# A change to a kernel

A Trainium2 kernel in raw Bass. Each change is traced through the code before it is run; then its result is given, and at the end why.

## The inputs

From the reference program:

~~~python
kernel_name = 'mk_decoder_preln_d1_seqx_r8_14fb7f'
~~~

The reference program's inputs, by name, type and shape:

~~~text
x: float32 [8, 128, 256]
ctx_2048: float32 [8, 128, 256]
mask_Bx1x2048_fk1: float32 [8, 1, 256]
L0_attn_w_qkv: float32 [768, 256]
L0_attn_w_out: float32 [256, 256]
L0_attn_w_c1: float32 [64, 256]
L0_attn_w_c2: float32 [1, 64]
L0_xattn_Wq: float32 [128, 128]
L0_xattn_bq: float32 [128]
L0_xattn_Wk: float32 [128, 128]
L0_xattn_bk: float32 [128]
L0_xattn_Wv: float32 [128, 128]
L0_xattn_bv: float32 [128]
L0_ffn_expert_bias: float32 [8]
L0_ffn_gate_w: float32 [8, 256]
L0_ffn_w1: float32 [8, 128, 256]
L0_ffn_w2: float32 [8, 256, 128]
L0_ffn_w3: float32 [8, 128, 256]
L0_ffn_sw1: float32 [128, 256]
L0_ffn_sw2: float32 [256, 128]
L0_ffn_sw3: float32 [128, 256]
~~~

## The kernel

This version passes the check below. Parts that the changes do not touch are left out, as marked.

~~~python
from contextlib import ExitStack
import concourse.bass as bass
from concourse import mybir
import numpy as np
F32 = mybir.dt.float32
BF16 = mybir.dt.bfloat16
ALU = mybir.AluOpType
ACT = mybir.ActivationFunctionType
AX = mybir.AxisListType
P = 128
B, D = 8, 256
PAIRS = B // 2
H = 16
HD1, HD2 = D // H, P // H
E = 8
KT = D // P
# ... lines 17 to 19 left out
EPS = 1e-5
SLOTS = 6
HOLDS = ((slice(0, 3), slice(3, 6, 2), slice(4, 5)),
         (slice(2, 5), slice(1, 6, 4), slice(0, 1)))
MASK_ROW, MASK_ROWS = SLOTS * HD2, 12
# ... lines 25 to 33 stand in the diff
        engine.wait_ge(sem, count)
class Chain:
    def __init__(self, engine, sem, links):
        self.engine, self.sem, self.links = engine, sem, links
    def start(self, turn):
        self.base, self.n = turn * self.links, 0
    def link(self, instruction):
        instruction.then_inc(self.sem, 1)
        self.n += 1
        self.engine.wait_ge(self.sem, self.base + self.n)
    def end(self):
        assert self.n == self.links, self.n
def decoder(nc, x, ctx_in, mask, wqkv, wout, wq, wk, wv, bq, bk, bv, ebias, gate, w13, w2,
            cos, sin, keep_qk, keep_kq, ident, lower, out):
    with ExitStack() as stack:
# ... lines 49 to 52 left out
        ps = stack.enter_context(nc.psum_tensor("ps", [P, 8, 512], F32))
# ... lines 54 to 58 left out
        ebias_sb = sb("ebias_sb", [P, E])
        gate_sb = sb("gate_sb", [P, KT, E])
        w13_sb = sb("w13_sb", [P, E + 1, KT, 2, P])
        w2_sb = sb("w2_sb", [P, E + 1, D])
# ... lines 63 to 72 left out
        x2 = sb("x2", [P, 2, D])
        xn1 = sb("xn1", [P, 2, D])
        xn2 = sb("xn2", [P, 2, D])
        xn3 = xn1
        xn1T = sb("xn1T", [P, KT, D])
        xn3T = xn1T
        stats = sb("stats", [P, 2, 6])
        moments = sb("moments", [P, 2, 2])
        settled = sb("settled", [P, 1])
        var_eps = sb("var_eps", [P, 2, 1])
# ... lines 83 to 114 left out
        ez = sb("ez", [P, 2, E])
        den = sb("den", [P, 2, E])
        score = sb("score", [P, 2, E])
        biased = sb("biased", [P, 2, E])
        above = sb("above", [P, 2, E, E])
        equal = sb("equal", [P, 2, E, E])
        rank = sb("rank", [P, 2, E])
        gates = sb("gates", [P, 2, E])
        g_bc = sb("g_bc", [P, E, D])
        mrow_q = g_bc[0:B, 0:6, :].bitcast(BF16).rearrange("b e (u t) -> b (e u) t", u=2)
        mrow_k = prob[0:B, 4:7, :].bitcast(BF16).rearrange("b e (u t) -> b (e u) t", u=4)
        u13 = sb("u13", [P, 2, 2, D])
        m_all, m_pen, m_r = u13[0:B, 0, 0], u13[0:B, 0, 1], u13[0:B, 1]
        th = sb("th", [P, 2, D])
        wu = sb("wu", [P, 2, D])
        hT = sb("hT", [P, 2, D])
# ... lines 131 to 136 left out
        d_mrow = nc.dram_tensor("d_mrow", [2, B, MASK_ROWS, D], BF16).ap()
# ... lines 138 to 152 left out
        var_ready = [sem(f"var_ready{n}") for n in range(3)]
# ... lines 154 to 213 left out
        o2_sb = sem("o2_sb")
        o2_st = sem("o2_st")
# ... lines 216 to 218 left out
        x2_ready = sem("x2_ready")
        ln3_chain = sem("ln3_chain")
        xn3_ready = sem("xn3_ready")
        xT3_ps = sem("xT3_ps")
        xT3_sb = sem("xT3_sb")
# ... lines 224 to 229 left out
        up = sem("up")
        u_ready = sem("u_ready")
        th_ready = sem("th_ready")
        wu_ready = sem("wu_ready")
        h_ready = sem("h_ready")
        down = sem("down")
        x3_ready = sem("x3_ready")
        out_st = sem("out_st")
# ... lines 238 to 241 left out
        def _(sp):
# ... lines 243 to 252 left out
            def self_part(j, c):
                sp.wait_ge((high1, mid1, parts1_ready)[c], j + 1)
                for n in range(2):
                    slots = HOLDS[n][c]
                    k = len(range(*slots.indices(SLOTS)))
                    sp.dma_start(d_stack1[n, slots].rearrange("c p t s -> p c (t s)"),
                                 parts1[:, c, n:n + 1, :].broadcast_to([P, k, 2 * D])).then_inc(parts1_st, 16)
# ... lines 260 to 276 left out
            def self_out_load(j, a):
                cols = slice(P * a, P * (a + 1))
                sp.wait_ge(o1_st[a], 16 * (j + 1))
                for k in range(KT):
                    half = d_o1[8 * k:8 * k + 8, :, cols]
                    sp.dma_start(o1d[:, k, cols], half[:, 0:HD1, :]).then_inc(o1_ld[a], 16)
                    sp.dma_start(o1s[:, k, cols], half[:, HD1:2 * HD1, :]).then_inc(o1_ld[a], 16)
# ... lines 284 to 288 left out
            def cross_stacks(i):
                for c, done in enumerate((high2, mid2, parts2_ready)):
                    sp.wait_ge(done, i + 1)
                    for n in range(2):
                        slots = HOLDS[n][c]
                        k = len(range(*slots.indices(SLOTS)))
                        sp.dma_start(d_stack2[n, slots].rearrange("c p a t -> p c (a t)"),
                                     parts2[:, c, n:n + 1].rearrange("p n a t -> p n (a t)")
                                     .broadcast_to([P, k, 2 * D])).then_inc(parts2_st, 16)
# ... lines 298 to 303 left out
            def cross_mask_rows(i):
                for a in range(2):
                    for n in range(2):
                        rows = d_mrow[n, bass.ds(2 * i + a, 1)].rearrange("a r (o t) -> (a r) o t", o=1)
                        sp.dma_start(stack2[a][n][MASK_ROW:MASK_ROW + MASK_ROWS],
                                     rows.broadcast_to([MASK_ROWS, H, D])).then_inc(stack2_ld[a], 16)
# ... lines 310 to 316 left out
            def cross_out(i, a):
                sp.wait_ge(o2_sb, 2 * i + a + 1)
                sp.dma_start(d_o2[a].rearrange("(g q) r t -> (q r) g t", q=4), o2[:]).then_inc(o2_st, 16)
                sp.wait_ge(o2_st, 16 * (2 * i + a + 1))
                sp.dma_start(o2d[:, a, :], d_o2[a, :, 0:HD2, :]).then_inc(o2_ld[a], 16)
                sp.dma_start(o2s[:, a, :], d_o2[a, :, HD2:2 * HD2, :]).then_inc(o2_ld[a], 16)
            def body(i, has_self, has_experts):
# ... lines 324 to 345 left out
                cross_out(i, 0)
                if has_self:
                    self_max(i + 1)
                cross_out(i, 1)
                if has_self:
                    self_out(i + 1)
                if has_self:
                    sp.wait_ge(x2_ready, 2 * i + 2)
                    load_masks(i + 1)
# ... lines 355 to 360 stand in the diff
                cols = slice(D * n, D * (n + 1))
                sp.dma_start(wqkv_sb[:, :, cols], wqkv[:, cols].rearrange("(k p) n -> p k n", p=P)
                             ).then_inc(ld_qkv[n], 16)
            sp.dma_start(w13_sb[:], w13).then_inc(ld_rest, 16)
            sp.dma_start(w2_sb[:], w2).then_inc(ld_rest, 16)
# ... lines 366 to 376 left out
            sp.wait_ge(mrow_st, 32)
            sp.wait_ge(fills2, 8)
            body(0, True, False)
# ... lines 380 to 387 stand in the diff
                pe.wait_ge(xn1_ready, j + 1)
                for k in range(KT):
                    for a in range(2):
                        mm = pe.transpose(ps[:, F0, D * k + P * a:D * k + P * (a + 1)],
                                          xn1[:, a, P * k:P * (k + 1)], id_f[:])
                mm.then_inc(xT1_ps, 1)
            def self_project(j, n):
# ... lines 395 to 397 left out
                for t in range(2):
                    for k in range(KT):
                        mm = pe.matmul(ps[:, (F1, F0)[n], D * t:D * (t + 1)],
                                       wqkv_sb[:, k, D * n + P * t:D * n + P * (t + 1)], xn1T[:, k, :],
                                       start=(k == 0), stop=(k == KT - 1))
                mm.then_inc(proj1, 1)
            def self_project_v(j):
# ... lines 405 to 407 left out
                for a in range(2):
                    for k in range(KT):
                        mm = pe.matmul(ps[:, F1, D * a:D * (a + 1)], xn1T[:, k, P * a:P * (a + 1)],
                                       wqkv_sb[:, k, 2 * D:3 * D], start=(k == 0), stop=(k == KT - 1))
                mm.then_inc(proj1, 1)
            def self_max_scores(j, chunks):
                for c in chunks:
# ... lines 415 to 422 left out
                    bank = ps[:, (F0, F1)[c % 2], :]
                    pe.matmul(bank, id_b[:], keep_sb[:, 0].rearrange("p g s -> p (g s)"), start=True, stop=False,
                              skip_group_check=True)
                    for n in range(4):
                        cols = slice(P * a, P * (a + 1))
                        mm = pe.matmul(bank[:, P * n:P * (n + 1)], stack1[0][0:A_ROWS, h0 + n, cols],
                                       stack1[1][0:A_ROWS, h0 + n, cols], start=False, stop=(n == 3),
                                       skip_group_check=True)
                    mm.then_inc(sa1, 1)
            def self_turn_max(j):
                pe.wait_ge(mparts1_ready, j + 1)
                mT = ps[:, F0, :].bitcast(BF16)
                for a in range(2):
                    mm = pe.transpose(mT[:, P * a:P * (a + 1)], mparts1[:, a], id_b[:])
                mm.then_inc(mT1_ps, 1)
            def self_exp_scores(j, c):
# ... lines 439 to 444 left out
                bank = ps[:, SELF_BANKS[c % 4], :]
                pe.matmul(bank, id_b[:], keep_sb[:, 1].rearrange("p g s -> p (g s)"), start=True, stop=False,
                          skip_group_check=True)
                for n in range(4):
                    cols = slice(P * a, P * (a + 1))
                    mm = pe.matmul(bank[:, P * n:P * (n + 1)], stack1[1][0:B_ROWS, h0 + n, cols],
                                   stack1[0][0:B_ROWS, h0 + n, cols], start=False, stop=(n == 3),
                                   skip_group_check=True)
                mm.then_inc(sb1, 1)
            def self_values(j, c):
# ... lines 455 to 458 left out
                for n in range(4):
                    mm = pe.matmul(ps[32 * n:32 * n + 32, F1, P * g:P * (g + 1)], v1[:, a, 4 * g + n, :],
                                   prob[:, c, P * n:P * (n + 1)], start=True, stop=True)
                mm.then_inc(pv1, 1)
# ... lines 463 to 467 left out
            def self_project_out(j, a):
                pe.wait_ge(attn_ready, 2 * j + a + 1)
                for k in range(KT):
                    mm = pe.matmul(ps[:, F0, D * a:D * (a + 1)], attnT[:, k, P * a:P * (a + 1)],
                                   wout_sb[:, k, :], start=(k == 0), stop=(k == KT - 1))
                mm.then_inc(oproj, 1)
            def cross_project_context(i):
# ... lines 475 to 479 left out
                for n in range(4):
                    mm = pe.matmul(ps[:, B0, P * n:P * (n + 1)], ctx_sb[:, n // 2, P * (n % 2):P * (n % 2 + 1)],
                                   wx_sb[:, 2, :], start=True, stop=True)
                mm.then_inc(ctx_proj, 1)
            def cross_project(i):
                pe.wait_ge(xn2_ready, i + 1)
                for a in range(2):
                    mm = pe.matmul(ps[:, A0 + a, 0:D], wx_sb[:, 0, :], xn2[:, a, :], start=True, stop=True)
                mm.then_inc(q2_proj, 1)
            def cross_max_scores(i, a, chunks):
                for c in chunks:
# ... lines 491 to 499 left out
                    for n in range(2):
                        h = 2 * (c % 8) + n
                        mm = pe.matmul(ps[:, A_BANKS[a][c % len(A_BANKS[a])], D * n:D * (n + 1)],
                                       stack2[a][0][0:A_ROWS, h, P * (c // 8):P * (c // 8 + 1)],
                                       stack2[a][1][0:A_ROWS, h, :], start=True, stop=True)
                    mm.then_inc(sa2, 1)
            def cross_turn_max(i, a):
# ... lines 507 to 510 left out
                for t in range(2):
                    mm = pe.transpose(mT[:, P * t:P * (t + 1)], mparts2[:, a, t], id_b[:])
                mm.then_inc(mT2_ps, 1)
            def cross_exp_scores(i, a, h0):
                if h0 == 0:
                    pe.wait_ge(mrow2_ld[a], 16 * (i + 1))
                for h in (h0, h0 + 1):
# ... lines 518 to 520 left out
                    for t in range(2):
                        mm = pe.matmul(ps[:, B0 + h % 2, D * t:D * (t + 1)],
                                       stack2[a][1][0:B_ROWS, h, P * t:P * (t + 1)],
                                       stack2[a][0][0:B_ROWS, h, :], start=True, stop=True)
                    mm.then_inc(sb2, 1)
            def cross_values(i, a, g, t):
# ... lines 527 to 534 left out
                for n in range(4):
                    h = 4 * g + n
                    mm = pe.matmul(ps[32 * n:32 * n + 32, PV + g // 2, D * (g % 2):D * (g % 2 + 1)],
                                   v2[:, 2 * a + t, h, :], prob[:, h % 8, D * t:D * (t + 1)],
                                   start=(t == 0), stop=(t == 1))
                if t == 1:
                    mm.then_inc(pv2g, 1)
            def cross_half(i, scores, values, t):
                if scores is not None:
# ... lines 544 to 599 stand in the diff
                if has_experts:
                    experts_rest(i - 1)
                if has_self:
                    pe.wait_ge(x1_ready, i + 1)
                    self_turn(j)
                if has_experts:
                    pe.wait_ge(x3_ready, i)
                for step in range(3):
                    if has_experts:
                        cross_max_scores(i, 0, range(4 * step, 4 * step + 4))
                    if has_self:
# ... lines 611 to 635 left out
                if has_self:
                    self_max_scores(j, range(7, 8))
                cross_half(i, None, (1, 0), 1)
                for g in (2, 3):
                    for t in range(2):
                        cross_half(i, (1, g), (1, g - 1), t)
                        if has_self and (g, t) == (2, 0):
                            self_turn_max(j)
                for t in range(2):
                    cross_half(i, None, (1, 3), t)
                if has_self:
# ... lines 647 to 659 stand in the diff
                self_project(0, n)
            self_project_v(0)
            pe.wait_ge(consts, 2)
# ... lines 663 to 669 left out
            for a in range(2):
                self_project_out(0, a)
            body(0, True, False)
# ... lines 673 to 679 stand in the diff
                act.wait_ge(xT1_ps, j + 1)
                act.copy(xn1T[:].rearrange("p k s -> p (k s)"), ps[:, F0, :]).then_inc(xT1_sb, 1)
            def self_split(j):
                act.wait_ge(rope_done, 2 * j + 2)
                act.copy(parts1[:, 0], qk1[:]).then_inc(high1, 1)
# ... lines 685 to 687 left out
                act.copy(v1[:, :, :, 0:HD1], ps[:, F1, :].rearrange("p (a h d) -> p a h d", a=2, h=H)
                         ).then_inc(v1_ready, 1)
                act.wait_ge(rest1_ready, j + 1)
                act.copy(parts1[:, 1], qk1[:]).then_inc(mid1, 1)
            def self_turn_max(j):
                act.wait_ge(mT1_ps, j + 1)
                act.copy(mT1[:], ps[0:3 * H, F0, :].bitcast(BF16)[:, 0:D]).then_inc(mT1_sb, 1)
            def self_exponential(j, c):
# ... lines 696 to 701 left out
                act.activation(prob[:, c, :], ps[:, SELF_BANKS[c % 4], :], ACT.Exp,
                               scale=float(HD1) ** -0.5).then_inc(exp1, 1)
# ... lines 704 to 708 left out
            def turn_max(i, a):
                act.wait_ge(mT2_ps, 2 * i + a + 1)
                act.copy(mT2[:, a, :], ps[0:3 * H, (PV, A0)[a], :].bitcast(BF16)[:, 0:D]).then_inc(mT2_sb, 1)
            def exponentials(i, a, heads):
                for h in heads:
# ... lines 714 to 719 left out
                    act.activation(prob[:, h % 8, :], ps[:, B0 + h % 2, :], ACT.Exp).then_inc(exp2, 1)
            def cross_out(i, a):
                act.wait_ge(pv2g, 8 * i + 4 * a + 4)
                wait(act, o2_st, 16 * (2 * i + a))
                act.copy(o2[:].rearrange("p g s -> p (g s)"), ps[:, PV:PV + 2, :].rearrange("p b n -> p (b n)")
                         ).then_inc(o2_sb, 1)
            def cross_high(i):
                act.wait_ge(qk2_done, 2 * i + 2)
                for a in range(2):
                    ins = act.copy(parts2[:, 0, :, a], qk2[:, a])
                ins.then_inc(high2, 1)
            def cross_mid(i):
                act.wait_ge(rest2_ready, i + 1)
# ... lines 733 to 759 stand in the diff
                act.copy(x2[:], x1[:]).then_inc(x2_based, 1)
            def body(i, has_self, has_experts):
                j, f = i + 1, i - 1
                if has_experts:
                    experts_gates(f, 1)
                cross_high(i)
                if has_experts:
                    tanh_up(f, 1)
                    experts_gates(f, 2)
                cross_mid(i)
                if has_experts:
                    experts_rest(f, 2)
# ... lines 772 to 780 left out
                cross_out(i, 0)
                exponentials(i, 1, range(4, 10))
                if has_self:
                    self_turn_max(j)
                exponentials(i, 1, range(10, 16))
                cross_out(i, 1)
                if has_self:
                    for c in range(8):
                        self_exponential(j, c)
# ... lines 790 to 799 stand in the diff
            act.dma_start(keep_f[:, 1, :], keep_kq).then_inc(ld_keep, 16)
            act.dma_start(m_all[:], mask.rearrange("b o t -> b (o t)")).then_inc(mall_ld, 16)
            self_tokens(0)
# ... lines 803 to 806 left out
            act.dma_start(bv_sb[:], bv.broadcast_to([P, P])).then_inc(ld_rest, 16)
            act.dma_start(ebias_sb[:], ebias.broadcast_to([P, E])).then_inc(ld_rest, 16)
            act.dma_start(gate_sb[:], gate.rearrange("(k p) n -> p k n", p=P)).then_inc(ld_rest, 16)
            act.dma_start(lower_sb[:].rearrange("p e f -> p (e f)"), lower.broadcast_to([P, E * E])).then_inc(ld_rest, 16)
# ... lines 811 to 815 left out
                    self_out(0, 0)
            self_out(0, 1)
            body(0, True, False)
# ... lines 819 to 826 stand in the diff
            def inverse_deviation(which, turn):
                pool.wait_ge(var_ready[which], turn + 1)
                nc.gpsimd.tensor_tensor(rstd[:], var_eps[:], minus_half[:], ALU.pow).then_inc(rstd_ready[which], 1)
            def self_parts(j):
                for n in range(2):
                    pool.wait_ge(rope_read, 2 * j + n + 1)
                    part = swapped[:, n, :].rearrange("p (g s) -> p g s", g=4)
                    nc.gpsimd.tensor_tensor(part, part, sin_sb[:].rearrange("p (o s) -> p o s", o=1)
                                            .broadcast_to([P, 4, P]), ALU.mult).then_inc(sin_done, 1)
# ... lines 836 to 841 left out
            def cross_mask_values(i):
                pool.wait_ge(v2t_ready, i + 1)
                pool.wait_ge(mbc_ld, 48 * (i + 1))
                wait(pool, pv2g, 8 * i)
                for n in range(4):
                    keep = m_col[:, n // 2, n % 2:n % 2 + 1].rearrange("p (o u) -> p o u", o=1)
# ... lines 848 to 859 stand in the diff
                inverse_deviation(1, i)
                if has_experts:
                    expert_product(f, 0)
                    expert_product(f, 1)
                cross_mask_values(i)
                if has_experts:
                    for n in range(2, NORM_AT + 1):
                        expert_product(f, n)
                if has_self:
                    inverse_deviation(0, j)
                if has_experts:
                    for n in range(NORM_AT + 1, E + 1):
# ... lines 872 to 893 left out
            body(0, True, False)
            with pool.Fori(1, PAIRS - 1) as i:
# ... lines 896 to 919 stand in the diff
                chain.end()
            mrow = Chain(dve, mrow_chain, 11)
            def mask_rows():
# ... lines 923 to 925 left out
                mrow.link(v.tensor_scalar(m_pen[:], m_all[:], -1.0, 1.0, ALU.mult, ALU.add))
                mrow.link(v.tensor_scalar(m_pen[:], m_pen[:], -NEG, None, ALU.mult))
                for n, src in enumerate((m_pen, m_all)):
                    part = [mrow_q[:, 3 * n + c, :] for c in range(3)]
                    mrow.link(v.tensor_copy(part[0], src[:]))
# ... lines 931 to 939 left out
                for c in range(3):
                    src = mrow_q[:, c:c + 1, :]
                    ins = v.tensor_copy(mrow_k[:, 3 + 3 * c:6 + 3 * c, :], src.broadcast_to([B, 3, D]))
                assert mrow.n == 10
                ins.then_inc(mrow_chain, 1)
            mp1 = Chain(dve, mp1_chain, 3)
            mp2 = Chain(dve, mp2_chain, 3)
            def max_parts(chain, turn, top, rest, parts, ready):
# ... lines 948 to 952 left out
                v.tensor_tensor(parts[:, :, 2, :], rest, parts[:, :, 1, :], ALU.subtract).then_inc(ready, 1)
# ... lines 954 to 965 left out
            def self_rope_sum(j, n):
                dve.wait_ge(rope_read, 2 * j + n + 1)
                dve.wait_ge(sin_done, 2 * j + n + 1)
                v.tensor_tensor(qk1[:, n, :], qk1[:, n, :], swapped[:, n, :], ALU.add).then_inc(rope_done, 1)
            def self_max(j):
                for c in range(8):
                    a, h0 = c // 4, 4 * (c % 4)
                    dve.wait_ge(sa1, 8 * j + c + 1)
                    v.tensor_reduce(max1[:, a, h0:h0 + 4], ps[:, (F0, F1)[c % 2], :].rearrange("p (g s) -> p g s", g=4),
                                    AX.X, ALU.max).then_inc(max1_done, 1)
                dve.wait_ge(max1_done, 8 * (j + 1))
                max_parts(mp1, j, max1[:], mrest1[:], mparts1, mparts1_ready)
            def self_normalise(j, a):
                cols = slice(P * a, P * (a + 1))
                dve.wait_ge(o1_ld[a], 64 * (j + 1))
                v.reciprocal(o1s[:, :, cols], o1s[:, :, cols]).then_inc(o1_inverse, 1)
                dve.wait_ge(o1_inverse, 2 * j + a + 1)
                v.tensor_tensor(attnT[:, :, cols], o1d[:, :, cols], o1s[:, :, cols], ALU.mult).then_inc(attn_ready, 1)
            def self_residual(j):
                dve.wait_ge(oproj, 2 * j + 2)
                wait(dve, x2_based, j)
                v.tensor_tensor(x1[:].rearrange("p a d -> p (a d)"), ps[:, F0, :],
                                x_in[:].rearrange("p a d -> p (a d)"), ALU.add).then_inc(x1_ready, 1)
# ... lines 989 to 993 left out
            def cross_bias(i):
                dve.wait_ge(mbc_ld, 48 * (i + 1))
                v.tensor_scalar(m_bcs[:], m_bc[:], float(HD2) ** -0.5, None, ALU.mult).then_inc(mbcs_ready, 1)
# ... lines 997 to 999 left out
                for a in range(2):
                    v.scalar_tensor_tensor(qk2[:, a, 0, :], ps[:, A0 + a, 0:D], bqk_sb[:, 0:1], m_bcs[:, a, :],
                                           ALU.add, ALU.mult)
                    v.scalar_tensor_tensor(qk2[:, a, 1, :], ps[:, A0 + a, D:2 * D], bqk_sb[:, 1:2], m_bc[:, a, :],
                                           ALU.add, ALU.mult).then_inc(qk2_done, 1)
# ... lines 1005 to 1010 left out
            def cross_rest(i):
                dve.wait_ge(high2, i + 1)
                for a in range(2):
                    ins = v.tensor_tensor(qk2[:, a], qk2[:, a], parts2[:, 0, :, a], ALU.subtract)
                ins.then_inc(rest2_ready, 1)
            def cross_low(i):
                dve.wait_ge(mid2, i + 1)
                dve.wait_ge(rest2_ready, i + 1)
                for a in range(2):
                    ins = v.tensor_tensor(parts2[:, 2, :, a], qk2[:, a], parts2[:, 1, :, a], ALU.subtract)
                ins.then_inc(parts2_ready, 1)
# ... lines 1022 to 1024 left out
            def cross_max(i, a, chunks):
                for c in chunks:
                    dve.wait_ge(sa2, 32 * i + 16 * a + c + 1)
                    v.tensor_reduce(max2[:, a, c // 8, 2 * (c % 8):2 * (c % 8) + 2],
                                    ps[:, A_BANKS[a][c % len(A_BANKS[a])], :].rearrange("p (g s) -> p g s", g=2), AX.X, ALU.max
                                    ).then_inc(max2_done, 1)
            def cross_out(i, a):
                x2c.start(2 * i + a)
                dve.wait_ge(o2_ld[a], 32 * (i + 1))
                x2c.link(v.reciprocal(o2s[:, a, :], o2s[:, a, :]))
                x2c.link(v.tensor_tensor(o2d[:, a, :], o2d[:, a, :], o2s[:, a, :], ALU.mult))
                x2c.link(v.tensor_tensor(o2d[:, a, :], o2d[:, a, :], m_bc[:, a, :], ALU.mult))
                dve.wait_ge(x2_based, i + 1)
# ... lines 1038 to 1096 stand in the diff
                if has_experts:
                    read_up(f, 0)
                    read_up(f, 1)
                cross_bias(i)
                if has_experts:
                    hidden(f, 0)
                cross_rest(i)
                if has_experts:
                    read_up(f, 2)
                    hidden(f, 1)
# ... lines 1107 to 1122 left out
                cross_max_parts(i, 0)
                cross_max(i, 1, range(16))
                cross_max_parts(i, 1)
# ... lines 1126 to 1139 stand in the diff
            dve.wait_ge(ld_ident, 16)
            dve.wait_ge(ld_keep, 32)
            v.tensor_copy(id_b[:], id_f[:]).then_inc(consts, 1)
            v.tensor_copy(keep_sb[:], keep_f[:].rearrange("p n (o s) -> p n o s", o=1).broadcast_to([P, 2, 4, P])
# ... lines 1144 to 1156 left out
            self_residual(0)
            dve.wait_ge(fills2, 6)
            body(0, True, False)
# ... lines 1160 to 1167 stand in the diff
    sign = np.where(np.arange(HD1 // 2) % 2 == 0, -1.0, 1.0)[:, None]
    cos = np.repeat(np.cos(angle), H, axis=0).astype(np.float32)
    sin = np.repeat(np.sin(angle) * sign, H, axis=0).astype(np.float32)
    q, k = np.arange(P)[:, None], np.arange(P)[None, :]
    keep = np.where((q - k >= 0) & (q - k < WINDOW), 0.0, MASKED).astype(np.float32)
    lower = (np.arange(E)[None, :] < np.arange(E)[:, None]).astype(np.float32).reshape(1, E * E)
    return cos, sin, keep, np.ascontiguousarray(keep.T), np.eye(P, dtype=np.float32), lower
def kernel(**inputs):
# ... lines 1176 to 1179 left out
    own = (head * HD1 + depth).reshape(-1)
    wqkv = get["L0_attn_w_qkv"]
    rows = np.concatenate([own, D + own, 2 * D + np.arange(D)])
# ... lines 1183 to 1206 left out
~~~

## The check

Each version is built for the chip and then run in the instruction-level simulator with its race detector on. The run must end, and the outputs must be finite and agree with the reference within bounds. A version can fail by a data race, a semaphore race, a deadlock, NaN or inf, wrong values, a read of memory that it has not written, or a refusal by the build. The simulator fills memory that was never written with NaN and refuses most reads of bytes that still belong to an earlier tile.

## Change 1, to the kernel above

~~~diff
--- before.py
+++ after.py
@@ -25,9 +25,23 @@
 MAX_ROW = 96
 A_ROWS, B_ROWS = MAX_ROW, MAX_ROW + 3
 A0, A1, B0, B1, PV, F0, F1 = 0, 1, 2, 3, 4, 6, 7
+BOTH, FIRST, SECOND = slice(0, 2), slice(0, 1), slice(1, 2)
+TURN0, TURN1 = PAIRS - 1, PAIRS
+def columns(batches):
+    return slice(P * batches.start, P * batches.stop)
+class Banks:
+    def __init__(self, up, gates, down):
+        self.up, self.gates, self.down = up, gates, down
+def banks_of(batches):
+    if batches == FIRST:
+        return Banks((A0, A1), B0, F1)
+    if batches == SECOND:
+        return Banks((B1, PV), PV + 1, F0)
+    return Banks((PV, B1), PV + 1, F1)
 SELF_BANKS = (F0, A1, B0, B1)
 A_BANKS = ((A0, A1, B0, B1), (A0, A1))
 NORM_AT = 5
+SECOND_AT = 2
 ORDER = (E,) + tuple(range(E))
 def wait(engine, sem, count):
     if not (isinstance(count, int) and count == 0):
@@ -355,6 +369,9 @@
             def store(i):
                 sp.wait_ge(x3_ready, i + 1)
                 sp.dma_start(out[bass.ds(2 * i, 2)].rearrange("a s d -> s a d"), x2[:]).then_inc(out_st, 16)
+            def store_batch(turn, a):
+                sp.wait_ge(x3_ready, turn + 1)
+                sp.dma_start(out[2 * (PAIRS - 1) + a], x2[:, a, :]).then_inc(out_st, 16)
             load_x(0)
             sp.dma_start(id_f[:], ident).then_inc(ld_ident, 16)
             for n in range(3):
@@ -380,8 +397,9 @@
             with sp.Fori(1, PAIRS - 1) as i:
                 body(i, True, True)
             body(PAIRS - 1, False, True)
-            store(PAIRS - 1)
-            sp.wait_ge(out_st, 16 * PAIRS)
+            store_batch(TURN0, 0)
+            store_batch(TURN1, 1)
+            sp.wait_ge(out_st, 16 * (PAIRS + 1))
         @block.tensor
         def _(pe):
             def self_turn(j):
@@ -544,56 +562,64 @@
                     cross_exp_scores(i, scores[0], 4 * scores[1] + 2 * t)
                 if values is not None:
                     cross_values(i, *values, t)
-            def experts_prepare(i, has_self):
+            def experts_prepare(i, batches=BOTH, has_self=False):
+                bank, rows = banks_of(batches), range(batches.start, batches.stop)
                 pe.wait_ge(xn3_ready, i + 1)
                 for k in range(KT):
-                    for a in range(2):
-                        mm = pe.transpose(ps[:, PV, D * k + P * a:D * k + P * (a + 1)],
+                    for a in rows:
+                        mm = pe.transpose(ps[:, bank.up[0], D * k + P * a:D * k + P * (a + 1)],
                                           xn3[:, a, P * k:P * (k + 1)], id_f[:])
                 mm.then_inc(xT3_ps, 1)
                 pe.wait_ge(xT3_sb, i + 1)
                 if has_self:
                     pe.wait_ge(o1_sb, 2 * i + 4)
-                for a in range(2):
+                for a in rows:
                     for k in range(KT):
-                        mm = pe.matmul(ps[:, F1, E * a:E * (a + 1)], xn3T[:, k, P * a:P * (a + 1)], gate_sb[:, k, :],
-                                       start=(k == 0), stop=(k == KT - 1))
+                        mm = pe.matmul(ps[:, bank.down, E * a:E * (a + 1)], xn3T[:, k, P * a:P * (a + 1)],
+                                       gate_sb[:, k, :], start=(k == 0), stop=(k == KT - 1))
                 mm.then_inc(logits, 1)
-            def expert_up(i, n):
-                e, u = ORDER[n], 9 * i + n
+            def expert_up(i, n, batches=BOTH):
+                e, u, cols = ORDER[n], 9 * i + n, columns(batches)
                 if n > 1:
                     pe.wait_ge(u_ready, u - 1)
                 for w in range(2):
                     for k in range(KT):
-                        mm = pe.matmul(ps[:, (PV, B1)[n % 2], D * w:D * (w + 1)], w13_sb[:, e, k, w, :], xn3T[:, k, :],
-                                       start=(k == 0), stop=(k == KT - 1))
+                        mm = pe.matmul(ps[:, banks_of(batches).up[n % 2], D * w + cols.start:D * w + cols.stop],
+                                       w13_sb[:, e, k, w, :], xn3T[:, k, cols], start=(k == 0), stop=(k == KT - 1))
                 mm.then_inc(up, 1)
-            def experts_gates(i, q):
+            def experts_gates(i, q, batches=BOTH):
                 if q == 0:
                     pe.wait_ge(gates_ready, i + 1)
                 else:
                     pe.wait_ge(g_sb, 4 * i + q)
                 for n in range(2):
-                    for a in range(2):
+                    for a in range(batches.start, batches.stop):
                         e = 2 * q + n
-                        mm = pe.matmul(ps[:, PV + 1, D * n + P * a:D * n + P * (a + 1)],
+                        mm = pe.matmul(ps[:, banks_of(batches).gates, D * n + P * a:D * n + P * (a + 1)],
                                        gates[:, a, e:e + 1].broadcast_to([P, P]), id_f[:], start=True, stop=True)
                 mm.then_inc(g_ps, 1)
-            def expert_down(i, n):
+            def expert_down(i, n, batches=BOTH):
                 e = ORDER[n]
                 pe.wait_ge(h_ready, 9 * i + n + 1)
-                for a in range(2):
-                    mm = pe.matmul(ps[:, F1, D * a:D * (a + 1)], hT[:, n % 2, P * a:P * (a + 1)], w2_sb[:, e, :],
-                                   start=(n == 0 and a == 0), stop=(n == E), skip_group_check=True)
+                for a in range(batches.start, batches.stop):
+                    mm = pe.matmul(ps[:, banks_of(batches).down, D * a:D * (a + 1)], hT[:, n % 2, P * a:P * (a + 1)],
+                                   w2_sb[:, e, :], start=(n == 0 and a == batches.start), stop=(n == E),
+                                   skip_group_check=True)
                 mm.then_inc(down, 1)
-            def experts_rest(i):
-                expert_up(i, 2)
+            def experts_first(i, batches=BOTH):
+                expert_up(i, 0, batches)
+                experts_gates(i, 0, batches)
+                expert_up(i, 1, batches)
+            def experts_rest(i, batches=BOTH):
+                expert_up(i, 2, batches)
                 for n in range(E + 1):
                     if n < 3:
-                        experts_gates(i, n + 1)
+                        experts_gates(i, n + 1, batches)
                     if n + 3 <= E:
-                        expert_up(i, n + 3)
-                    expert_down(i, n)
+                        expert_up(i, n + 3, batches)
+                    expert_down(i, n, batches)
+                    if n == 6 and batches == FIRST:
+                        experts_prepare(TURN1, SECOND)
             def body(i, has_self, has_experts):
                 j = i + 1
                 cross_project(i)
@@ -647,13 +673,10 @@
                     for c in range(9):
                         self_step(j, c)
                     cross_project_context(j)
-                experts_prepare(i, has_self)
-                if has_self:
+                    experts_prepare(i, has_self=True)
                     for a in range(2):
                         self_project_out(j, a)
-                expert_up(i, 0)
-                experts_gates(i, 0)
-                expert_up(i, 1)
+                    experts_first(i)
             pe.wait_ge(ld_ident, 16)
             self_turn(0)
             for n in range(2):
@@ -673,7 +696,11 @@
             with pe.Fori(1, PAIRS - 1) as i:
                 body(i, True, True)
             body(PAIRS - 1, False, True)
-            experts_rest(PAIRS - 1)
+            experts_prepare(TURN0, FIRST)
+            experts_first(TURN0, FIRST)
+            experts_rest(TURN0, FIRST)
+            experts_first(TURN1, SECOND)
+            experts_rest(TURN1, SECOND)
         @block.scalar
         def _(act):
             def self_tokens(j):
@@ -733,27 +760,36 @@
                 for a in range(2):
                     ins = act.copy(parts2[:, 1, :, a], qk2[:, a])
                 ins.then_inc(mid2, 1)
-            def experts_tokens(i):
+            def experts_tokens(i, batches=BOTH):
+                cols = columns(batches)
                 act.wait_ge(xT3_ps, i + 1)
-                act.copy(xn3T[:].rearrange("p k s -> p (k s)"), ps[:, PV, :]).then_inc(xT3_sb, 1)
-            def experts_logits(i):
+                act.copy(xn3T[:, :, cols],
+                         ps[:, banks_of(batches).up[0], :].rearrange("p (k s) -> p k s", k=KT)[:, :, cols]
+                         ).then_inc(xT3_sb, 1)
+            def experts_logits(i, batches=BOTH):
                 act.wait_ge(logits, i + 1)
-                act.activation(ez[:].rearrange("p a e -> p (a e)"), ps[:, F1, 0:2 * E], ACT.Exp, scale=-1.0
+                act.activation(ez[:, batches, :].rearrange("p a e -> p (a e)"),
+                               ps[:, banks_of(batches).down, E * batches.start:E * batches.stop], ACT.Exp, scale=-1.0
                                ).then_inc(ez_ready, 1)
-            def tanh_up(i, n):
+            def tanh_up(i, n, batches=BOTH):
+                cols = columns(batches)
                 act.wait_ge(u_ready, 9 * i + n + 1)
-                if n >= 2:
+                if n >= 2 or batches == SECOND:
                     act.wait_ge(h_ready, 9 * i + n - 1)
-                act.activation(th[:, n % 2, :], u13[:, n % 2, 0, :], ACT.Tanh, scale=0.5).then_inc(th_ready, 1)
-            def experts_gates(i, q):
+                act.activation(th[:, n % 2, cols], u13[:, n % 2, 0, cols], ACT.Tanh, scale=0.5).then_inc(th_ready, 1)
+            def experts_gates(i, q, batches=BOTH):
+                cols = columns(batches)
                 act.wait_ge(g_ps, 4 * i + q + 1)
-                act.copy(g_bc[:, 2 * q:2 * q + 2, :].rearrange("p e t -> p (e t)"), ps[:, PV + 1, :]
+                act.copy(g_bc[:, 2 * q:2 * q + 2, cols],
+                         ps[:, banks_of(batches).gates, :].rearrange("p (e t) -> p e t", e=2)[:, :, cols]
                          ).then_inc(g_sb, 1)
-            def experts_rest(i, first):
+            def experts_rest(i, first, batches=BOTH):
                 for n in range(first, E + 1):
-                    tanh_up(i, n)
+                    tanh_up(i, n, batches)
                     if 0 < n < 3:
-                        experts_gates(i, n + 1)
+                        experts_gates(i, n + 1, batches)
+                    if n == 7 and batches == FIRST:
+                        experts_tokens(TURN1, SECOND)
             def residual_base(i):
                 act.wait_ge(x1_ready, i + 1)
                 wait(act, out_st, 16 * i)
@@ -790,10 +826,10 @@
                         if c == 4:
                             self_out(j, 0)
                     self_out(j, 1)
-                experts_tokens(i)
-                experts_logits(i)
-                experts_gates(i, 0)
-                tanh_up(i, 0)
+                    experts_tokens(i)
+                    experts_logits(i)
+                    experts_gates(i, 0)
+                    tanh_up(i, 0)
             act.dma_start(cos_sb[:], cos).then_inc(ld_tables, 16)
             act.dma_start(sin_sb[:], sin).then_inc(ld_tables, 16)
             act.dma_start(keep_f[:, 0, :], keep_qk).then_inc(ld_keep, 16)
@@ -819,8 +855,13 @@
             with act.Fori(1, PAIRS - 1) as i:
                 body(i, True, True)
             body(PAIRS - 1, False, True)
-            experts_gates(PAIRS - 1, 1)
-            experts_rest(PAIRS - 1, 1)
+            experts_tokens(TURN0, FIRST)
+            for turn, batches in ((TURN0, FIRST), (TURN1, SECOND)):
+                experts_logits(turn, batches)
+                experts_gates(turn, 0, batches)
+                tanh_up(turn, 0, batches)
+                experts_gates(turn, 1, batches)
+                experts_rest(turn, 1, batches)
         @block.gpsimd
         def _(pool):
             nc.gpsimd.memset(minus_half[:], -0.5).then_inc(small_fills, 1)
@@ -848,12 +889,12 @@
                     ins = nc.gpsimd.tensor_tensor(v2[:, n, :, 0:HD2], v2t[:, n, :].rearrange("p (h d) -> p h d", h=H),
                                                   keep.broadcast_to([P, H, HD2]), ALU.mult)
                 ins.then_inc(v2_ready, 1)
-            def expert_product(i, n):
-                u = 9 * i + n
+            def expert_product(i, n, batches=BOTH):
+                u, cols = 9 * i + n, columns(batches)
                 pool.wait_ge(u_ready, u + 1)
-                if n >= 2:
+                if n >= 2 or batches == SECOND:
                     pool.wait_ge(h_ready, u - 1)
-                nc.gpsimd.tensor_tensor(wu[:, n % 2, :], u13[:, n % 2, 0, :], u13[:, n % 2, 1, :], ALU.mult
+                nc.gpsimd.tensor_tensor(wu[:, n % 2, cols], u13[:, n % 2, 0, cols], u13[:, n % 2, 1, cols], ALU.mult
                                         ).then_inc(wu_ready, 1)
             def body(i, has_self, has_experts):
                 j, f = i + 1, i - 1
@@ -896,24 +937,28 @@
                 body(i, True, True)
             body(PAIRS - 1, False, True)
             for n in range(E + 1):
-                expert_product(PAIRS - 1, n)
+                expert_product(TURN0, n, FIRST)
+                if n == SECOND_AT:
+                    inverse_deviation(2, TURN1)
+            for n in range(E + 1):
+                expert_product(TURN1, n, SECOND)
         @block.vector
         def _(dve):
             v = nc.vector
             ln = [Chain(dve, s, 2) for s in (ln1_chain, ln2_chain, ln3_chain)]
-            def layer_norm(which, turn, src, xn, ready):
+            def layer_norm(which, turn, src, xn, ready, batches=BOTH):
                 chain = ln[which]
                 chain.start(turn)
-                for a in range(2):
+                for a in range(batches.start, batches.stop):
                     ins = v.bn_stats(stats[:, a, :], src[:, a, :])
                 chain.link(ins)
                 v.memset(settled[:], 0.0)
-                for a in range(2):
+                for a in range(batches.start, batches.stop):
                     ins = v.bn_aggr(moments[:, a, :], stats[:, a, :])
                 chain.link(ins)
-                v.tensor_scalar(var_eps[:], moments[:, :, 1:2], EPS, None, ALU.add).then_inc(var_ready[which], 1)
+                v.tensor_scalar(var_eps[:, batches], moments[:, batches, 1:2], EPS, None, ALU.add).then_inc(var_ready[which], 1)
                 dve.wait_ge(rstd_ready[which], turn + 1)
-                for a in range(2):
+                for a in range(batches.start, batches.stop):
                     ins = v.tensor_scalar(xn[:, a, :], src[:, a, :], moments[:, a, 0:1], rstd[:, a, :],
                                           ALU.subtract, ALU.mult)
                 ins.then_inc(ready, 1)
@@ -1038,59 +1083,69 @@
                 v.tensor_tensor(x2[:, a, :], x2[:, a, :], o2d[:, a, :], ALU.add).then_inc(x2_ready, 1)
                 x2c.end()
             route = Chain(dve, route_chain, 7)
-            def experts_norm(i):
-                dve.wait_ge(x2_ready, 2 * i + 2)
-                layer_norm(2, i, x2, xn3, xn3_ready)
-            def read_up(i, n):
+            def experts_norm(i, batches=BOTH):
+                dve.wait_ge(x2_ready, 2 * PAIRS if batches == SECOND else 2 * i + batches.stop)
+                layer_norm(2, i, x2, xn3, xn3_ready, batches)
+            def read_up(i, n, batches=BOTH):
+                cols = columns(batches)
                 dve.wait_ge(up, 9 * i + n + 1)
-                if n >= 2:
+                if n >= 2 or batches == SECOND:
                     dve.wait_ge(th_ready, 9 * i + n - 1)
                     dve.wait_ge(wu_ready, 9 * i + n - 1)
-                src = ps[:, (PV, B1)[n % 2], :].rearrange("p (w t) -> p w t", w=2)
+                src = ps[:, banks_of(batches).up[n % 2], :].rearrange("p (w t) -> p w t", w=2)[:, :, cols]
                 if ORDER[n] == E:
-                    ins = v.tensor_copy(u13[:, n % 2], src)
+                    ins = v.tensor_copy(u13[:, n % 2, :, cols], src)
                 else:
                     dve.wait_ge(g_sb, 4 * i + ORDER[n] // 2 + 1)
-                    ins = v.tensor_tensor(u13[:, n % 2], src,
-                                          g_bc[:, ORDER[n]:ORDER[n] + 1, :].broadcast_to([P, 2, D]), ALU.mult)
+                    gate_row = g_bc[:, ORDER[n]:ORDER[n] + 1, cols]
+                    ins = v.tensor_tensor(u13[:, n % 2, :, cols], src,
+                                          gate_row.broadcast_to([P, 2, cols.stop - cols.start]), ALU.mult)
                 ins.then_inc(u_ready, 1)
-            def hidden(i, n):
+            def hidden(i, n, batches=BOTH):
+                cols = columns(batches)
                 dve.wait_ge(th_ready, 9 * i + n + 1)
                 dve.wait_ge(wu_ready, 9 * i + n + 1)
-                if n >= 2:
+                if n >= 2 or batches == SECOND:
                     dve.wait_ge(down, 9 * i + n - 1)
-                v.scalar_tensor_tensor(hT[:, n % 2, :], th[:, n % 2, :], 1.0, wu[:, n % 2, :], ALU.add, ALU.mult
-                                       ).then_inc(h_ready, 1)
-            def experts_route(i):
+                v.scalar_tensor_tensor(hT[:, n % 2, cols], th[:, n % 2, cols], 1.0, wu[:, n % 2, cols],
+                                       ALU.add, ALU.mult).then_inc(h_ready, 1)
+            def experts_route(i, batches=BOTH):
+                b, nb = batches, batches.stop - batches.start
                 dve.wait_ge(ez_ready, i + 1)
                 route.start(i)
-                route.link(v.tensor_scalar(den[:], ez[:], 1.0, None, ALU.add))
-                route.link(v.reciprocal(score[:], den[:]))
-                route.link(v.tensor_tensor(biased[:], score[:],
-                                           ebias_sb[:].rearrange("p (o e) -> p o e", o=1).broadcast_to([P, 2, E]),
+                route.link(v.tensor_scalar(den[:, b], ez[:, b], 1.0, None, ALU.add))
+                route.link(v.reciprocal(score[:, b], den[:, b]))
+                route.link(v.tensor_tensor(biased[:, b], score[:, b],
+                                           ebias_sb[:].rearrange("p (o e) -> p o e", o=1).broadcast_to([P, nb, E]),
                                            ALU.add))
-                other = biased[:].rearrange("p a (o f) -> p a o f", o=1).broadcast_to([P, 2, E, E])
-                own = biased[:].rearrange("p a (e o) -> p a e o", o=1).broadcast_to([P, 2, E, E])
-                v.tensor_tensor(above[:], other, own, ALU.is_gt)
-                route.link(v.tensor_tensor(equal[:], other, own, ALU.is_equal))
-                route.link(v.tensor_tensor(equal[:], equal[:],
+                other = biased[:, b].rearrange("p a (o f) -> p a o f", o=1).broadcast_to([P, nb, E, E])
+                own = biased[:, b].rearrange("p a (e o) -> p a e o", o=1).broadcast_to([P, nb, E, E])
+                v.tensor_tensor(above[:, b], other, own, ALU.is_gt)
+                route.link(v.tensor_tensor(equal[:, b], other, own, ALU.is_equal))
+                route.link(v.tensor_tensor(equal[:, b], equal[:, b],
                                            lower_sb[:].rearrange("p (o e) f -> p o e f", o=1)
-                                           .broadcast_to([P, 2, E, E]), ALU.mult))
-                route.link(v.tensor_tensor(above[:], above[:], equal[:], ALU.add))
-                route.link(v.tensor_reduce(rank[:], above[:], AX.X, ALU.add))
-                v.scalar_tensor_tensor(gates[:], rank[:], 2.0, score[:], ALU.is_lt, ALU.mult
+                                           .broadcast_to([P, nb, E, E]), ALU.mult))
+                route.link(v.tensor_tensor(above[:, b], above[:, b], equal[:, b], ALU.add))
+                route.link(v.tensor_reduce(rank[:, b], above[:, b], AX.X, ALU.add))
+                v.scalar_tensor_tensor(gates[:, b], rank[:, b], 2.0, score[:, b], ALU.is_lt, ALU.mult
                                        ).then_inc(gates_ready, 1)
                 route.end()
-            def experts_rest(i, first, meanwhile=None):
+            def experts_rest(i, first, batches=BOTH, meanwhile=None):
                 for n in range(first, E + 1):
-                    read_up(i, n)
-                    hidden(i, n - 1)
+                    read_up(i, n, batches)
+                    hidden(i, n - 1, batches)
                     if n == NORM_AT and meanwhile is not None:
                         self_norm(meanwhile)
-                hidden(i, E)
+                    if n == SECOND_AT and batches == FIRST:
+                        cross_out(PAIRS - 1, 1)
+                        experts_norm(TURN1, SECOND)
+                hidden(i, E, batches)
+                if batches == FIRST:
+                    experts_route(TURN1, SECOND)
                 dve.wait_ge(down, 9 * (i + 1))
-                v.scalar_tensor_tensor(x2[:].rearrange("p a d -> p (a d)"), ps[:, F1, :], 0.5,
-                                       x2[:].rearrange("p a d -> p (a d)"), ALU.mult, ALU.add).then_inc(x3_ready, 1)
+                v.scalar_tensor_tensor(x2[:, batches], ps[:, banks_of(batches).down, :]
+                                       .rearrange("p (a d) -> p a d", a=2)[:, batches], 0.5,
+                                       x2[:, batches], ALU.mult, ALU.add).then_inc(x3_ready, 1)
             def body(i, has_self, has_experts):
                 j, f = i + 1, i - 1
                 cross_norm(i)
@@ -1126,14 +1181,13 @@
                 if has_self:
                     self_max(j)
                 cross_out(i, 0)
-                cross_out(i, 1)
-                experts_norm(i)
-                if has_self:
+                if has_self:
+                    cross_out(i, 1)
+                    experts_norm(i)
                     cross_value_bias(j)
                     for a in range(2):
                         self_normalise(j, a)
-                experts_route(i)
-                if has_self:
+                    experts_route(i)
                     self_residual(j)
             dve.wait_ge(small_fills, 1)
             self_norm(0)
@@ -1160,8 +1214,11 @@
             with dve.Fori(1, PAIRS - 1) as i:
                 body(i, True, True)
             body(PAIRS - 1, False, True)
-            read_up(PAIRS - 1, 0)
-            experts_rest(PAIRS - 1, 1)
+            experts_norm(TURN0, FIRST)
+            experts_route(TURN0, FIRST)
+            for turn, batches in ((TURN0, FIRST), (TURN1, SECOND)):
+                read_up(turn, 0, batches)
+                experts_rest(turn, 1, batches)
 def _tables():
     inv = 1.0 / 10000.0 ** (np.arange(0, HD1, 2, dtype=np.float32) / HD1)
     angle = np.outer(inv, np.arange(P, dtype=np.float32)).astype(np.float32)
~~~

### Trace

1. Hunks in order.
- Constants: TURN0 = 3, TURN1 = 4 (PAIRS = 4). Banks for FIRST are up (A0,A1), gates B0, down F1. For SECOND they are up (B1,PV), gates PV+1, down F0. BOTH keeps (PV,B1), PV+1, F1. SECOND_AT = 2.
- SP: two `store_batch` DMAs and a final wait of 16*5 on out_st.
- PE: every expert helper takes `batches`. The last pair's experts run as two turns. SECOND's prepare sits after FIRST's `expert_down` n = 6.
- ACT: tokens, logits, tanh and gates are sliced by columns. SECOND's tokens follow tanh 7.
- Pool: sliced products, plus `inverse_deviation(2, TURN1)` after product 2.
- DVE: sliced norm, route, read_up, hidden and residual. `cross_out(3,1)` moves into FIRST's rest at n = 2. `experts_rest` has a new parameter before `meanwhile`.

2. Semaphore totals. Turns 0 to 2 are unchanged, so the per-turn counters start turn 3 at 3 (xn3_ready, xT3_ps, logits, gates_ready, x3_ready), 27 (up, u, th, wu, h, down) and 12 (g_ps, g_sb). Turns 3 and 4 add 1, 9 and 4 each. Waits such as `9 * i + n + 1` with i = 4, n = 0 give 37, the first increment of turn 4. `dve.wait_ge(down, 9 * (i + 1))` is 36, then 45. x2_ready: FIRST waits 2*3+1 = 7 (after `cross_out(3,0)`), SECOND waits 8. Chains: ln3 base for turn 4 is 8, after four turns of 2. Route base is 28, and its links are den, score, biased, equal, equal, above, rank = 7. x2c turn is 7. out_st: 3 stores plus 2 gives 80, and the wait asks for 80; only the full total is waited on after both are issued, so sharing the semaphore is harmless.

3. Does FIRST write a bank still being read? The transposes go to A0. Its last readers are DVE's `cross_max(3,1)` and ACT's `turn_max(3,1)` from `(PV, A0)[a]`. The DVE reader precedes `xn3_ready` on DVE, and PE waits `xn3_ready` 4. The ACT reader feeds the max rows that PE waits for in `pe.wait_ge(mrow2_ld[a], 16 * (i + 1))` before the second half's exp scores. The load chain itself is in left-out lines, but rows B need those bytes. A1 is read only by cross_max, so it is covered too. B0 held exp scores read by ACT. `cross_values` reads all of prob, whose exp2 wait is in left-out lines, and `gates_ready` 4 follows `ez_ready`, which ACT raises after its exponentials in strict FIFO. That second path closes B0 from printed lines.

4. F1 in FIRST: turn 2's residual read it, and PE has `pe.wait_ge(x3_ready, i)` = 3 in body 3. Logits take columns 0:8. Down 0 starts with `start=(n == 0 and a == batches.start)` in the same bank while ACT may still read logits? h_ready 28 needs tanh_up(3,0), which follows experts_logits on ACT. That read is over.

5. SECOND's banks. B1 takes the transposes at n = 6, columns 128:256 and 384:512. Its ACT exponentials ended before FIRST's ez. F0 takes logits at 8:16. Its last reader was DVE's `self_residual(3)`, ahead of xn3_ready 5. PV and PV+1 were read by ACT `cross_out(3,1)` into o2; xn3_ready 5 follows DVE `cross_out(3,1)`, which waits o2_ld, which follows o2_sb. F1 keeps FIRST's partial sums meanwhile. The PSUM page says first_mm clears a bank's bits, and F0/B1 are not F1, so those sums survive. SECOND's down starts with a = 1, clearing F0 once, then n = 1..8 accumulate.

6. Accumulation inside expert_up: w = 0 ends both k before w = 1's start clears the bits; data remains. The SECOND matmul output is columns 128:256 and 384:512, and read_up takes the same slice.

7. Possible cycle around n = 6/7. PE after down 6 waits xn3_ready 5 (DVE at n = 2), transposes, then waits xT3_sb 5. ACT reaches tokens after tanh 7, needing u_ready 35 and h_ready 33. read_up(3,7) needs up 35, issued by PE at n = 4. hidden 5 precedes it. ACT therefore arrives. DVE's hidden 6 needs down 32 (down 4), already issued. hidden 7 needs th 35, raised before tokens. PE then does down 7 and 8. hidden 8 needs tanh 8, which comes after tokens, so it arrives as well.

8. DVE at n = 2: cross_out(3,1) needs SP's loads, which follow the copy in ACT's body, issued before any of the last pair's expert work on ACT. The norm waits rstd_ready 5. Pool raises it after product 2, needing u_ready 30 (read_up 2, done) and h_ready 28 (hidden 0, done). There is no knot. Before that, DVE's FIRST norm needs rstd_ready 4; the Pool line for turn 3 is in left-out lines of its body, which the diff does not alter.

9. The route of TURN1 is placed before FIRST's down wait. It needs ez_ready 5, from ACT after tanh 8, with logits from PE at n = 6. ACT's next gate wait depends on this route, and DVE reaches it without needing that gate. PE's gates wait follows down 8, which needs only hidden 8. This ends cleanly.

10. WAR on shared buffers. xn3T: ACT writes 128:256 while PE reads 0:128. gates: DVE writes batch 1 while PE's reads were batch 0. u13, th, wu, hT and g_bc are split by column; batch 1's former users were turn 2. SECOND's waits at n = 0 (35) and n = 1 (36) are met by FIRST's own work and are stricter than needed. xn3 batch 1's old PE reads ended before turn 3. x2[:, 0] is stored while DVE changes x2[:, 1]; these are disjoint.

11. Pool computes rstd over all of var_eps. In FIRST, var_eps[:, 1] holds the cross norm's value, written and finite. In SECOND, DVE's write of var_eps[:, 1] follows rstd_ready 4. Pool's rewrite of rstd[:, 0] follows var_ready 5, after DVE's FIRST normalisation, with two chain waits between. No unwritten bytes are read.

12. Same-engine reads on DVE: the VectorE page warns that a read after a write needs a semaphore. bn_stats of x2[:, 1] waits x2_ready 8. Route and norm links keep their waits. The residual reads x2[:, b] written before those waits.

13. Shapes: u13 slice [P,2,128], gate row broadcast [P,2,128], route [P,1,8,8], residual [P,1,256], ez slice merged to [P,8], stores [128,256]. These are legal views, fp32 into PSUM, and Pool touches SBUF only.

14. Signature: DVE's `experts_rest(i, first, batches=BOTH, meanwhile=None)`. The body's call is left out. A positional third argument would break the build; a keyword would not. It cannot be settled from printed lines. The BOTH forms in the loop keep old banks and counts, and `experts_prepare(i, has_self=True)` keeps the o1_sb wait.

15. Weighing: no printed line leads to a fault. The riskiest new access is SECOND's use of PV/PV+1 and B1 beside FIRST, closed by `pe.wait_ge(xn3_ready, i + 1)` at 5 behind `dve.wait_ge(o2_ld[a], 32 * (i + 1))`. What remains is the unseen call of step 14. The forecast is a pass.

Verdict before the run: it passes the check (chance of passing: 86 in 100).

### Result

The version passed the check.

## Why change 1 passed

A near version failed with a data race:

~~~text
PsumBankConflict: PSUM bank conflict (core 0): PE WRITE(ps) and the earlier Activation READ(ps) both use PSUM bank 4, partitions 0-31, and nothing orders them: the earlier instruction is Activation instruction #283 and engine PE is only synchronized with Activation instructions through #282.
Prior Instruction I-2883 : ACT TensorCopy wait:S[o2_st]>=112 out=[dt.float32@o2_set:[[1024, 128], [1, 1024]]] in=[dt.float32@ps_set+2048:[[4096, 128], [1, 1024]]]  update:S[o2_sb]++1
[cut]
~~~

From that version to this one:

~~~diff
--- before.py
+++ after.py
@@ -34,5 +34,9 @@
         self.up, self.gates, self.down = up, gates, down
 def banks_of(batches):
-    return Banks((A0, A1), B0, F0) if batches == SECOND else Banks((PV, B1), PV + 1, F1)
+    if batches == FIRST:
+        return Banks((A0, A1), B0, F1)
+    if batches == SECOND:
+        return Banks((B1, PV), PV + 1, F0)
+    return Banks((PV, B1), PV + 1, F1)
 SELF_BANKS = (F0, A1, B0, B1)
 A_BANKS = ((A0, A1, B0, B1), (A0, A1))
~~~

The change moves `cross_out(PAIRS - 1, 1)` on DVE into the first turn's `experts_rest`, and lets `experts_norm(TURN0, FIRST)` start at x2_ready 7. So xn3_ready 4 no longer shows that ACT has finished its `cross_out(3, 1)` copy out of PV and PV+1, banks 4 and 5.

What keeps this right is `return Banks((A0, A1), B0, F1)` for FIRST. The first turn never writes those banks. SECOND's `Banks((B1, PV), PV + 1, F0)` does, but PE reaches it after xn3_ready 5. DVE raises that after its own `cross_out(3, 1)`, which waits `o2_ld`. SP issues those loads only after `o2_sb`, the increment on the ACT copy.

The near version gave FIRST `(PV, B1), PV + 1, F1`. Its message names the ACT read with `S[o2_st]>=112`, which is 16 * (2 * 3 + 1), the copy for a = 1, and a PE write to bank 4. The PE write is likely the first turn's transpose into `bank.up[0]`; the printed message does not identify it. The rule is the message's: one bank and partitions 0-31 used by two engines with nothing ordering them. The PSUM page says such an overlap raises a collision error on trn2.

The trace in hindsight. The forecast was right. Steps 5 and 15 decide it: PV and PV+1 are written only behind xn3_ready 5, which follows the ACT copy through o2_sb and o2_ld. Steps 3 and 4 cleared the banks given to FIRST. Recounted, the totals 36, 45, 80, 28 and the waits 35 and 33 hold. One sentence of step 3 is false: A1 is not read only by `cross_max`. DVE also reads it through `ps[:, A0 + a, 0:D]` with a = 1, and ACT's `self_exponential` reads it through `SELF_BANKS`. Those reads come before `cross_max(3, 1)`, so its conclusion for A1 stands. Step 3 leaned on left-out max-row loads, step 8 on the unprinted Pool line for rstd_ready 4, and step 14 left the call of `experts_rest` in the DVE body open. The result settles that the build accepts that call and that no race or deadlock was reported there.

To carry over. When a batch's work is started before another batch's last PSUM evacuation, take each bank the early work writes and find the wait that places that write after the bank's last reader; a ready semaphore that used to cover both batches may now cover only one.
